# A change to a kernel

A Trainium2 kernel in raw Bass. Each change is traced through the code before it is run; then its result is given, and at the end why.

## The inputs

The reference program's inputs, by name, type and shape:

~~~text
dense_ctx: float32 [1024, 16]
ids: int32 [1024, 32]
tbl_0: float32 [1250, 64]
tbl_1: float32 [12500, 64]
tbl_2: float32 [12500, 64]
tbl_3: float32 [125000, 64]
tbl_4: float32 [125000, 64]
tbl_5: float32 [12500, 64]
tbl_6: float32 [125000, 64]
tbl_7: float32 [1250, 64]
tbl_8: float32 [1000, 64]
tbl_9: float32 [12500, 64]
tbl_10: float32 [1000, 64]
tbl_11: float32 [12500, 64]
tbl_12: float32 [1250, 64]
tbl_13: float32 [1000, 64]
tbl_14: float32 [12500, 64]
tbl_15: float32 [1250, 64]
tbl_16: float32 [1000, 64]
tbl_17: float32 [12500, 64]
tbl_18: float32 [1000, 64]
tbl_19: float32 [1250, 64]
tbl_20: float32 [1250, 64]
tbl_21: float32 [1000, 64]
tbl_22: float32 [1000, 64]
tbl_23: float32 [12500, 64]
tbl_24: float32 [1000, 64]
tbl_25: float32 [1250, 64]
tbl_26: float32 [1250, 64]
tbl_27: float32 [1250, 64]
tbl_28: float32 [1000, 64]
tbl_29: float32 [1000, 64]
tbl_30: float32 [1000, 64]
tbl_31: float32 [1000, 64]
W_top1: float32 [208, 512]
b_top1: float32 [512]
W_top2: float32 [512, 256]
b_top2: float32 [256]
W_top3: float32 [256, 1]
L0_rec_W1: float32 [128, 1024]
L0_rec_b1: float32 [128]
L0_rec_W2: float32 [128, 2048]
L0_rec_b2: float32 [128]
~~~

## The kernel

This version passes the check below.

~~~python
import concourse.bass as bass
from concourse import mybir
from contextlib import ExitStack
B = 1024
F = 32
D = 64
O = 128
H = 64
DENSE = 16
HID1, HID2 = 512, 256
M1, M2 = HID1 // 128, HID2 // 128
P = 128
CB = 8
N = CB * D
CHUNKS = B // CB
PAIRS = CHUNKS // 2
BT = B // P
GS = P // F
PAIR_GATHERS = 2 * CB // GS
ROW = B * D + 1024
SH = P // F
HALF = F // 2
REM = 2 * HALF
K1 = HALF // SH
K2 = F // SH - K1
A2 = H // F
T_NEAR = A2 * K1
T_SPLIT = T_NEAR + K2
U = 6
def build_dlrm(nc, a):
    fp32 = mybir.dt.float32
    fp32r = mybir.dt.float32r
    i32 = mybir.dt.int32
    ALU = mybir.AluOpType
    ACT = mybir.ActivationFunctionType
    ctx = ExitStack()
    with ctx:
        def sb(name, shape, dt=fp32):
            return ctx.enter_context(nc.sbuf_tensor(name, shape, dt))
        def ps(name, shape):
            return ctx.enter_context(nc.psum_tensor(name, shape, fp32))
        def sem(name):
            return ctx.enter_context(nc.semaphore(name))
        emb = nc.dram_tensor("emb_rows", [2 * F, ROW], fp32, kind="Internal")
        ids_n = sb("ids_n", [PAIRS, GS, PAIR_GATHERS, F], i32)
        ids_f = sb("ids_f", [PAIRS, PAIR_GATHERS, F * GS])
        table_row = sb("table_row", [P, 1])
        idx_all = sb("idx_all", [P, PAIR_GATHERS, PAIRS], i32)
        idx = [sb(f"idx_{s}", [P, PAIR_GATHERS], i32) for s in range(3)]
        gathered = [sb(f"gathered_{s}", [P, PAIR_GATHERS, D]) for s in range(3)]
        ident = sb("ident", [P, P])
        bias1 = sb("bias1", [P, 1])
        bias2 = sb("bias2", [P, 1])
        w1T = sb("w1T", [P, K1, O])
        w1remT = sb("w1remT", [3 * REM, 2, O], fp32r)
        w2T = sb("w2T", [P, K2, O])
        w2hi = sb("w2hi", [P, T_SPLIT, O], fp32r)
        w2lo = sb("w2lo", [P, T_SPLIT, O], fp32r)
        w16hi = sb("w16hi", [P, HALF], fp32r)
        h0 = [sb(f"h0_{s}", [P, N]) for s in range(2)]
        near = [sb(f"near_{s}", [P, K1, N]) for s in range(3)]
        far = [sb(f"far_{s}", [P, K2, N]) for s in range(2)]
        rem_a = sb("rem_a", [REM, N])
        rem_b = sb("rem_b", [REM, N])
        rem_prod = sb("rem_prod", [REM, N])
        rem_parts = sb("rem_parts", [3 * REM, N], fp32r)
        prod1 = sb("prod1", [P, K1, N])
        x1 = sb("x1", [H, N])
        x1rep = sb("x1rep", [P, A2, N])
        pnear = sb("pnear", [P, A2, K1, N])
        pfar = sb("pfar", [P, A2, K2, N])
        phi = sb("phi", [P, T_SPLIT, N], fp32r)
        plo = sb("plo", [P, T_SPLIT, N], fp32r)
        z1 = sb("z1", [P, B])
        z2 = sb("z2", [P, B])
        dense_n = sb("dense_n", [P, BT, DENSE])
        wt1a = sb("wt1a", [P, HID1])
        wt1b = sb("wt1b", [P, HID1])
        wt2 = sb("wt2", [P, HID1 // P, HID2])
        wt3 = sb("wt3", [P, HID2 // P])
        bt1 = sb("bt1", [P, HID1 // P])
        bt2 = sb("bt2", [P, HID2 // P])
        y = sb("y", [1, B])
        acc1 = [ps(f"acc1_{s}", [P, N]) for s in range(2)]
        acc2 = [ps(f"acc2_{s}", [P, N]) for s in range(2)]
        x1p = [ps(f"x1p_{s}", [P, A2 * N]) for s in range(2)]
        tp = [x1p[1][:, h * N:(h + 1) * N] for h in range(2)]
        top_acc = [acc1[0], acc1[1], tp[0], tp[1]]
        w1n = near[2][:, 0:2, :].rearrange("o a n -> o (a n)")
        w1rem = [near[2][:, 2, 3 * REM * u:3 * REM * (u + 1)] for u in range(2)]
        w2n = far[1][:, :, :].rearrange("o a n -> o (a n)")
        w1wide = prod1[:, :, :].rearrange("o a n -> o (a n)")
        w2wide = pnear[:, :, :, :].rearrange("o a k n -> o (a k n)")
        w2staged = pfar[:, 0, :, :]
        w1staged = pfar[:, 1, 0, :]
        hid1 = [pnear[:, 0, :, :], pnear[:, 1, :, :]]
        hid2 = [prod1[:, 2 * h:2 * h + 2, :] for h in range(2)]
        w1_in = sem("w1_in")
        w2_in = sem("w2_in")
        small_in = sem("small_in")
        top_in = sem("top_in")
        ids_in = sem("ids_in")
        ids_float = sem("ids_float")
        ids_turned = sem("ids_turned")
        idx_all_ready = sem("idx_all_ready")
        idx_ready = sem("idx_ready")
        lookups_begun = sem("lookups_begun")
        rows_gathered = [sem(f"rows_gathered_{s}") for s in range(3)]
        emb_stored = sem("emb_stored")
        top_zero = sem("top_zero")
        ident_zero = sem("ident_zero")
        ident_ready = sem("ident_ready")
        w1_step = sem("w1_step")
        w1_staged = sem("w1_staged")
        w1_second = sem("w1_second")
        w2_wide = sem("w2_wide")
        w2_second = sem("w2_second")
        far_staged = sem("far_staged")
        near_staged = sem("near_staged")
        part_hi = sem("part_hi")
        tp_filled = sem("tp_filled")
        tp_copied = sem("tp_copied")
        near_in = [sem(f"near_in_{s}") for s in range(3)]
        far_in = [sem(f"far_in_{s}") for s in range(2)]
        x1rep_in = sem("x1rep_in")
        x1p_ready = sem("x1p_ready")
        rem_in = sem("rem_in")
        rem_prod_ready = sem("rem_prod_ready")
        rem_hi_ready = sem("rem_hi_ready")
        rem_lo_ready = sem("rem_lo_ready")
        stores_begun = sem("stores_begun")
        copies_begun = sem("copies_begun")
        p1_ready = sem("p1_ready")
        pnear_ready = sem("pnear_ready")
        pfar_ready = sem("pfar_ready")
        hi_near_ready = sem("hi_near_ready")
        hi_far_ready = sem("hi_far_ready")
        lo_near_ready = sem("lo_near_ready")
        lo_far_ready = sem("lo_far_ready")
        hi_near_used = sem("hi_near_used")
        far_used = sem("far_used")
        lo_used = sem("lo_used")
        acc1_ready = sem("acc1_ready")
        acc2_ready = sem("acc2_ready")
        x1_ready = sem("x1_ready")
        z1_ready = sem("z1_ready")
        z2_ready = sem("z2_ready")
        dense_placed = sem("dense_placed")
        top_mm = sem("top_mm")
        top_ready = sem("top_ready")
        y_mm = sem("y_mm")
        y_ready = sem("y_ready")
        y_stored = sem("y_stored")
        GATHERS = 16 * PAIR_GATHERS
        STORES = 16 * 2
        LOADS = 16 * (1 + K1)
        SMALL_DMAS = 3
        TOP_DMAS = 7
        def diagonals(wide, shift, row0=0):
            base = wide[:, 64 * row0 + shift:64 * row0 + shift + 1]
            return bass.AP(base.tensor, base.offset, [list(base.ap[0]), [SH, K1], [65, F], [1, SH]])
        def in_tiles(staged):
            return staged.rearrange("o (k i q) -> o k i q", k=K1, i=F)
        def columns(staged):
            return [staged[:, k * P:(k + 1) * P] for k in range(K1)]
        def flat(t):
            return t.rearrange("p k o -> p (k o)")
        W1_TURN = (columns(w1staged), P)
        REM_TURN = (w1rem, 3 * REM)
        FAR_TURNS = [(columns(w2staged[:, h, :]), P) for h in range(A2)]
        NEAR_TURNS = [(columns(w2staged[:, A2 + h, :]), P) for h in range(A2)]
        DENSE_TURNS = [([dense_n[:, 4 * h + t, :] for t in range(4)], DENSE) for h in range(2)]
        N_TURNS = 2 + len(FAR_TURNS) + len(NEAR_TURNS) + len(DENSE_TURNS)
        def software_pipeline(eng, step):
            for c in range(U):
                step(c, 0, c, c)
            turns = CHUNKS // U - 1
            with eng.Fori(1, turns) as turn:
                for u in range(U):
                    step(turn * U + u, turn, u, None)
            for c in range(turns * U, CHUNKS):
                step(c, c // U, c % U, c)
        def within(at, ahead):
            return at is None or at + ahead < CHUNKS
        def begun(at):
            return at is None or at > 0
        block = ctx.enter_context(nc.Block())
        @block.gpsimd
        def _(pool):
            nc.gpsimd.memset(ident[:, :], 0.0).then_inc(ident_zero, 1)
            pool.wait_ge(ident_zero, 1)
            nc.gpsimd.affine_select(out=ident[:, :], in_=ident[:, :], compare_op=ALU.not_equal, fill=1.0,
                                    base=0, pattern=[[-1, P]], channel_multiplier=1).then_inc(ident_ready, 1)
            nc.gpsimd.memset(wt1a[0:H, :], 0.0)
            nc.gpsimd.memset(z1[0:H, :], 0.0).then_inc(top_zero, 1)
            pool.wait_ge(idx_all_ready, 1)
            def place_idx(pair, s):
                nc.gpsimd.tensor_copy(idx[s][:, :].unsqueeze(2), idx_all[:, :, bass.ds(pair, 1)]).then_inc(idx_ready, 1)
                pool.wait_ge(idx_ready, pair + 1)
                pool.sem_inc(lookups_begun, 1)
            def gather(g, s):
                nc.gpsimd.indirect_dma_start(
                    out=gathered[s][:, g, :], out_offset=None, in_=a["tables"],
                    in_offset=bass.IndirectOffsetOnAxis(ap=idx[s][:, g:g + 1], axis=0)).then_inc(rows_gathered[s], 16)
            def remainder_products(pair):
                pool.wait_ge(rem_in, 32 * pair + 32)
                pool.wait_ge(rem_lo_ready, pair)
                nc.gpsimd.tensor_tensor(rem_prod[:, :], rem_a[:, :], rem_b[:, :], ALU.mult).then_inc(rem_prod_ready, 1)
            for pair in range(3):
                place_idx(pair, pair)
                for g in range(PAIR_GATHERS):
                    gather(g, pair)
            def step(c, turn, u, at):
                pair, odd = turn * (U // 2) + u // 2, u % 2
                if within(at, 2):
                    pool.wait_ge(acc1_ready, c + 2)
                    pool.wait_ge(near_in[(u + 2) % 3], LOADS * (turn * (U // 3)) + LOADS * ((u + 2) // 3 + 1))
                    nc.gpsimd.tensor_tensor(prod1[:, :, :], near[(u + 2) % 3][:, :, :],
                                            h0[odd][:, :].unsqueeze(1).to_broadcast([P, K1, N]), ALU.mult
                                            ).then_inc(p1_ready, 1)
                if odd and within(at, 3):
                    remainder_products(pair + 2)
                if not odd and within(at, 2):
                    pool.wait_ge(rem_hi_ready, pair + 2)
                    pool.wait_ge(p1_ready, c + 3)
                    nc.gpsimd.tensor_tensor(rem_parts[2 * REM:3 * REM, :], rem_prod[:, :],
                                            rem_parts[0:REM, :].bitcast(fp32), ALU.subtract).then_inc(rem_lo_ready, 1)
                    pool.wait_ge(rem_lo_ready, pair + 2)
                if within(at, 7 - odd):
                    if not odd:
                        pool.wait_ge(emb_stored, STORES * pair + STORES)
                        place_idx(pair + 3, u // 2)
                    for g in range(2 * odd, 2 * odd + 2):
                        gather(g, u // 2)
            remainder_products(1)
            software_pipeline(pool, step)
        @block.sync
        def _(sp):
            sp.dma_start(ids_n[:, :, :, :], a["ids"].rearrange("(r q g) f -> r q g f", q=GS, g=PAIR_GATHERS)
                         ).then_inc(ids_in, 16)
            sp.dma_start(table_row[:, :], a["table_rows"]).then_inc(ids_in, 16)
            sp.dma_start(w1n, a["L0_rec_W1"]).then_inc(w1_in, 16)
            sp.dma_start(w2n, a["L0_rec_W2"]).then_inc(w2_in, 16)
            sp.dma_start(bias1[:, :], a["L0_rec_b1"].rearrange("(p one) -> p one", one=1)).then_inc(small_in, 16)
            sp.dma_start(bias2[:, :], a["L0_rec_b2"].rearrange("(p one) -> p one", one=1)).then_inc(small_in, 16)
            sp.dma_start(dense_n[:, :, :], a["dense_ctx"].rearrange("(t p) c -> p t c", p=P)).then_inc(small_in, 16)
            def load_near(col, s2, s3):
                sp.dma_start(h0[s2][:, :], bass.AP(emb, col, [[ROW, F], [0, SH], [1, N]])).then_inc(near_in[s3], 16)
                for k in range(K1):
                    src = bass.AP(emb, SH * k * ROW + col, [[ROW, F], [ROW, SH], [1, N]])
                    sp.dma_start(near[s3][:, k, :], src).then_inc(near_in[s3], 16)
            def load_far(col, s):
                for k in range(K2):
                    src = bass.AP(emb, SH * (K1 + k) * ROW + col, [[ROW, F], [ROW, SH], [1, N]])
                    sp.dma_start(far[s][:, k, :], src).then_inc(far_in[s], 16)
            def load_rem(col):
                for t, f0 in ((rem_a, 0), (rem_b, HALF)):
                    src = bass.AP(emb, f0 * ROW + col, [[ROW, HALF], [N, 2], [1, N]])
                    sp.dma_start(t[:, :], src).then_inc(rem_in, 16)
            def replicate_x1():
                for h in range(A2):
                    src = x1[F * h:F * (h + 1), :].unsqueeze(1).to_broadcast([F, SH, N])
                    sp.dma_start(x1rep[:, h, :], src).then_inc(x1rep_in, 16)
            def store_rows(pair, s, fills):
                sp.wait_ge(rows_gathered[s], GATHERS * fills)
                sp.sem_inc(stores_begun, 1)
                for f0 in (0, F):
                    dst = bass.AP(emb, f0 * ROW + pair * (2 * N), [[ROW, F], [PAIR_GATHERS * D, GS], [1, PAIR_GATHERS * D]])
                    sp.dma_start(dst, gathered[s][:, :, :]).then_inc(emb_stored, 16)
            store_rows(0, 0, 1)
            sp.wait_ge(emb_stored, STORES)
            load_rem(0)
            load_near(0, 0, 0)
            load_far(0, 0)
            load_near(N, 1, 1)
            store_rows(1, 1, 1)
            sp.wait_ge(x1_ready, 1)
            replicate_x1()
            sp.wait_ge(w2_wide, 1)
            sp.wait_ge(w2_second, 1)
            load_far(N, 1)
            sp.wait_ge(emb_stored, 2 * STORES)
            sp.wait_ge(rem_prod_ready, 1)
            load_rem(2 * N)
            sp.wait_ge(tp_copied, 2)
            sp.wait_ge(p1_ready, 1)
            load_near(2 * N, 0, 2)
            sp.wait_ge(top_zero, 1)
            sp.dma_start(wt1a[0:DENSE, :], a["W_top1"][2 * O - H:2 * O - H + DENSE, :]).then_inc(top_in, 16)
            sp.dma_start(wt1a[H:P, :], a["W_top1"][0:O - H, :]).then_inc(top_in, 16)
            sp.dma_start(wt1b[:, :], a["W_top1"][O - H:2 * O - H, :]).then_inc(top_in, 16)
            sp.dma_start(wt2[:, :, :], a["W_top2"].rearrange("(k p) n -> p k n", p=P)).then_inc(top_in, 16)
            with nc.allow_non_contiguous_dma(reason="short columns of biases"):
                sp.dma_start(wt3[:, :], a["W_top3"].rearrange("(k p) one -> p (k one)", p=P)).then_inc(top_in, 16)
                sp.dma_start(bt1[:, :], a["b_top1"].rearrange("(k p) -> p k", p=P)).then_inc(top_in, 16)
                sp.dma_start(bt2[:, :], a["b_top2"].rearrange("(k p) -> p k", p=P)).then_inc(top_in, 16)
            def step(c, turn, u, at):
                pair, odd = turn * (U // 2) + u // 2, u % 2
                if within(at, 1):
                    sp.wait_ge(x1_ready, c + 2)
                    sp.sem_inc(copies_begun, 1)
                    sp.wait_ge(x1p_ready, c + 1)
                    replicate_x1()
                if odd and within(at, 3):
                    sp.wait_ge(emb_stored, STORES * pair + 3 * STORES)
                    sp.wait_ge(rem_prod_ready, pair + 2)
                    load_rem((c + 3) * N)
                if within(at, 3):
                    sp.wait_ge(pnear_ready, c + 1)
                    sp.wait_ge(p1_ready, c + 2)
                    load_near((c + 3) * N, 1 - odd, u % 3)
                if within(at, 2):
                    sp.wait_ge(pfar_ready, c + 1)
                    load_far((c + 2) * N, odd)
                if not odd and within(at, 5):
                    store_rows(pair + 2, (u // 2 + 2) % 3, turn + (u // 2 + 2) // 3 + 1)
            software_pipeline(sp, step)
            sp.wait_ge(y_ready, 2)
            sp.dma_start(a["out"].rearrange("b one -> one b"), y[:, :]).then_inc(y_stored, 16)
            sp.wait_ge(y_stored, 16)
        @block.vector
        def _(dve):
            dve.wait_ge(ids_in, 32)
            nc.vector.tensor_copy(ids_f[:, :, :].rearrange("r g (f q) -> r g f q", q=GS),
                                  ids_n[:, :, :, :].rearrange("r q g f -> r g f q")).then_inc(ids_float, 1)
            dve.wait_ge(ids_turned, 1)
            nc.vector.tensor_scalar(idx_all[:, :, :], tp[0][:, 0:PAIR_GATHERS * PAIRS].rearrange(
                "p (g r) -> p g r", g=PAIR_GATHERS), table_row[:, :], None, ALU.add).then_inc(idx_all_ready, 1)
            dve.wait_ge(w1_in, 16)
            w1im = w1n.rearrange("o (i m) -> o i m", i=F)
            w1mi = w1n.rearrange("o (m i) -> o i m", i=F)
            wide1 = w1wide.rearrange("o (i m) -> o i m", m=2 * F)
            nc.vector.tensor_tensor(wide1[:, :, 0:F], w1im, w1mi, ALU.add)
            nc.vector.tensor_tensor(wide1[:, :, F:2 * F], w1im, w1mi, ALU.add)
            for u in range(2):
                last = nc.vector.memset(w1rem[u], 0.0)
            last.then_inc(w1_step, 1)
            dve.wait_ge(w1_step, 1)
            nc.vector.tensor_copy(w1wide[:, 0:65 * (F - 1) + 1:65], w1n[:, 0:(F + 1) * (F - 1) + 1:F + 1]).then_inc(w1_step, 1)
            w16 = w1wide[:, HALF:HALF + 65 * (HALF - 1) + 1:65]
            nc.vector.tensor_copy(w16hi[:, :], w16).then_inc(w1_step, 1)
            dve.wait_ge(w1_step, 3)
            nc.vector.tensor_copy(in_tiles(w1staged), diagonals(w1wide, 0)).then_inc(w1_staged, 1)
            for u in range(2):
                hi0, lo1, hi2 = (w1rem[u][:, b * REM + u:(b + 1) * REM:2] for b in range(3))
                nc.vector.tensor_copy(hi0, w16hi[:, :].bitcast(fp32))
                nc.vector.tensor_tensor(lo1, w16, w16hi[:, :].bitcast(fp32), ALU.subtract)
                last = nc.vector.tensor_copy(hi2, w16hi[:, :].bitcast(fp32))
            last.then_inc(w1_second, 1)
            dve.wait_ge(w2_in, 16)
            wide2 = w2wide.rearrange("o (h m) -> o h m", m=2 * F)
            nc.vector.tensor_copy(wide2[:, :, 0:F], w2n.rearrange("o (h m) -> o h m", m=F)).then_inc(w2_wide, 1)
            dve.wait_ge(w2_wide, 1)
            dve.wait_ge(w2_second, 1)
            for h in range(A2):
                last = nc.vector.tensor_copy(in_tiles(w2staged[:, h, :]), diagonals(w2wide, SH * K1, F * h))
            last.then_inc(far_staged, 1)
            dve.wait_ge(tp_filled, 1)
            nc.vector.tensor_copy(flat(w1T[:, :, :]), tp[0][:, 0:K1 * P]).then_inc(tp_copied, 1)
            dve.wait_ge(tp_filled, 2)
            nc.vector.tensor_copy(flat(w1remT[:, :, :]), tp[1][0:3 * REM, 0:2 * P]).then_inc(tp_copied, 1)
            dve.wait_ge(tp_filled, 3)
            nc.vector.tensor_copy(flat(w2T[:, :, :]), tp[0][:, :]).then_inc(tp_copied, 1)
            for h in range(T_SPLIT // K1):
                hi, lo = (flat(w[:, K1 * h:K1 * (h + 1), :]) for w in (w2hi, w2lo))
                dve.wait_ge(tp_filled, 4 + h)
                nc.vector.tensor_copy(hi, tp[1 - h % 2][:, :]).then_inc(part_hi, 1)
                dve.wait_ge(part_hi, h + 1)
                nc.vector.tensor_tensor(lo, tp[1 - h % 2][:, :], hi.bitcast(fp32), ALU.subtract).then_inc(tp_copied, 1)
            dve.wait_ge(top_zero, 1)
            for h in range(2):
                dve.wait_ge(tp_filled, 7 + h)
                last = nc.vector.tensor_copy(z1[0:DENSE, h * N:(h + 1) * N], tp[h][0:DENSE, :])
                last.then_inc(tp_copied, 1)
            last = None
            def products1(s):
                dve.wait_ge(near_in[s], LOADS)
                nc.vector.tensor_tensor(prod1[:, :, :], near[s][:, :, :],
                                        h0[s][:, :].unsqueeze(1).to_broadcast([P, K1, N]), ALU.mult).then_inc(p1_ready, 1)
            dve.wait_ge(rem_in, 32)
            nc.vector.tensor_tensor(rem_prod[:, :], rem_a[:, :], rem_b[:, :], ALU.mult).then_inc(rem_prod_ready, 1)
            dve.wait_ge(rem_hi_ready, 1)
            nc.vector.tensor_tensor(rem_parts[2 * REM:3 * REM, :], rem_prod[:, :],
                                    rem_parts[0:REM, :].bitcast(fp32), ALU.subtract).then_inc(rem_lo_ready, 1)
            products1(0)
            dve.wait_ge(acc1_ready, 1)
            products1(1)
            def products2(out, h0part, s, k):
                return nc.vector.tensor_tensor(
                    out, h0part.unsqueeze(1).to_broadcast([P, A2, k, N]),
                    x1p[s][:, :].rearrange("p (a n) -> p a n", a=A2).unsqueeze(2).to_broadcast([P, A2, k, N]), ALU.mult)
            def low(parts, whole):
                return nc.vector.tensor_tensor(plo[:, parts, :], whole.rearrange("p a k n -> p (a k) n"),
                                               phi[:, parts, :].bitcast(fp32), ALU.subtract)
            def step(c, turn, u, at):
                odd = u % 2
                dve.wait_ge(x1p_ready, c + 1)
                dve.wait_ge(near_in[u % 3], LOADS * (turn * (U // 3)) + LOADS * (u // 3 + 1))
                if begun(at):
                    dve.wait_ge(lo_near_ready, c)
                products2(pnear[:, :, :, :], near[u % 3][:, :, :], odd, K1).then_inc(pnear_ready, 1)
                dve.wait_ge(far_in[odd], 16 * K2 * (turn * (U // 2)) + 16 * K2 * (u // 2 + 1))
                if begun(at):
                    dve.wait_ge(lo_far_ready, c)
                    dve.wait_ge(far_used, c)
                products2(pfar[:, :, :, :], far[odd][:, :, :], odd, K2).then_inc(pfar_ready, 1)
                dve.wait_ge(hi_near_ready, c + 1)
                if begun(at):
                    dve.wait_ge(lo_used, c)
                low(slice(0, T_NEAR), pnear[:, :, :, :]).then_inc(lo_near_ready, 1)
                dve.wait_ge(hi_far_ready, c + 1)
                low(slice(T_NEAR, T_SPLIT), pfar[:, 0:1, :, :]).then_inc(lo_far_ready, 1)
            software_pipeline(dve, step)
        @block.tensor
        def _(pe):
            pe.wait_ge(ident_ready, 1)
            pe.wait_ge(ids_float, 1)
            for g in range(PAIR_GATHERS):
                mm = nc.tensor.transpose(tp[0][:, g * PAIRS:(g + 1) * PAIRS], ids_f[:, g, :],
                                         ident[0:PAIRS, 0:PAIRS])
            mm.then_inc(ids_turned, 1)
            pe.wait_ge(idx_all_ready, 1)
            def turn(n, sources, rows):
                if n >= 2:
                    pe.wait_ge(tp_copied, n - 1)
                for k, src in enumerate(sources):
                    mm = nc.tensor.transpose(tp[n % 2][0:rows, k * P:(k + 1) * P], src, ident[:, :])
                mm.then_inc(tp_filled, 1)
            pe.wait_ge(w1_staged, 1)
            turn(0, *W1_TURN)
            pe.wait_ge(w1_second, 1)
            turn(1, *REM_TURN)
            pe.wait_ge(far_staged, 1)
            turn(2, *FAR_TURNS[1])
            pe.wait_ge(near_staged, 1)
            for h in range(A2):
                turn(3 + h, *NEAR_TURNS[h])
            turn(5, *FAR_TURNS[0])
            pe.wait_ge(small_in, 16 * SMALL_DMAS)
            for h in range(2):
                turn(6 + h, *DENSE_TURNS[h])
            def layer1(s):
                for k in range(K1):
                    nc.tensor.matmul(acc1[s][:, :], w1T[:, k, :], prod1[:, k, :], start=(k == 0), stop=False)
                nc.tensor.matmul(acc1[s][:, :], w1remT[:, s, :], rem_parts[:, :],
                                 start=False, stop=True).then_inc(acc1_ready, 1)
            def high(s, parts):
                for t in parts:
                    nc.tensor.matmul(acc2[s][:, :], w2lo[:, t, :], phi[:, t, :], start=(t == 0), stop=False)
                    mm = nc.tensor.matmul(acc2[s][:, :], w2hi[:, t, :], phi[:, t, :], start=False, stop=(t == T_SPLIT - 1))
                return mm
            def low(s, parts):
                for t in parts:
                    mm = nc.tensor.matmul(acc2[s][:, :], w2hi[:, t, :], plo[:, t, :], start=False, stop=False)
                return mm
            def whole(s):
                for k in range(K2):
                    mm = nc.tensor.matmul(acc2[s][:, :], w2T[:, k, :], pfar[:, 1, k, :], start=False, stop=False)
                return mm
            pe.wait_ge(rem_lo_ready, 1)
            for c in range(2):
                pe.wait_ge(p1_ready, c + 1)
                layer1(c)
            def step(c, turn, u, at):
                pair, odd = turn * (U // 2) + u // 2, u % 2
                pe.wait_ge(hi_near_ready, c + 1)
                if at is None or at >= 2:
                    pe.wait_ge(z2_ready, c - 1)
                high(odd, range(0, T_NEAR)).then_inc(hi_near_used, 1)
                if within(at, 2):
                    pe.wait_ge(p1_ready, c + 3)
                    pe.wait_ge(rem_lo_ready, pair + 2)
                    pe.wait_ge(z1_ready, c + 1)
                    layer1(odd)
                pe.wait_ge(pfar_ready, c + 1)
                whole(odd).then_inc(far_used, 1)
                pe.wait_ge(lo_near_ready, c + 1)
                low(odd, range(0, T_NEAR))
                pe.wait_ge(lo_far_ready, c + 1)
                low(odd, range(T_NEAR, T_SPLIT)).then_inc(lo_used, 1)
                pe.wait_ge(hi_far_ready, c + 1)
                high(odd, range(T_NEAR, T_SPLIT)).then_inc(acc2_ready, 1)
            software_pipeline(pe, step)
            pe.wait_ge(top_in, 16 * TOP_DMAS)
            pe.wait_ge(tp_copied, N_TURNS)
            pe.wait_ge(z1_ready, CHUNKS)
            for h in range(2):
                cols = slice(h * N, (h + 1) * N)
                pe.wait_ge(z2_ready, (h + 1) * CHUNKS // 2)
                for m in range(M1):
                    n, mc = h * M1 + m, slice(m * P, (m + 1) * P)
                    if n >= len(top_acc):
                        pe.wait_ge(top_ready, n - len(top_acc) + 1)
                    acc = top_acc[n % len(top_acc)]
                    nc.tensor.matmul(acc[:, :], wt1a[:, mc], z1[:, cols], start=True, stop=False)
                    nc.tensor.matmul(acc[:, :], wt1b[:, mc], z2[:, cols], start=False, stop=True).then_inc(top_mm, 1)
            for h in range(2):
                for m in range(M2):
                    n = 2 * M1 + h * M2 + m
                    pe.wait_ge(top_ready, max((h + 1) * M1, n - len(top_acc) + 1))
                    for k in range(M1):
                        mm = nc.tensor.matmul(top_acc[n % len(top_acc)][:, :], wt2[:, k, m * P:(m + 1) * P],
                                              hid1[h][:, k, :], start=(k == 0), stop=(k == M1 - 1))
                    mm.then_inc(top_mm, 1)
            for h in range(2):
                pe.wait_ge(top_ready, 2 * M1 + (h + 1) * M2)
                for k in range(M2):
                    mm = nc.tensor.matmul(acc2[h][0:1, :], wt3[:, k:k + 1], hid2[h][:, k, :],
                                          start=(k == 0), stop=(k == M2 - 1))
                mm.then_inc(y_mm, 1)
        @block.scalar
        def _(act):
            def relu_sums(acc, bias, rows, z, c, ready):
                for b in range(CB):
                    cols = slice(b * D, (b + 1) * D)
                    ins = nc.scalar.activation(acc[rows, cols], acc[rows, cols], ACT.Relu, bias=bias[rows, :],
                                               accum_out=z[rows, bass.ds(c * CB + b, 1)])
                ins.then_inc(ready, 1)
            def hidden1(s):
                nc.scalar.activation(x1[:, :], acc1[s][0:H, :], ACT.Relu, bias=bias1[0:H, :]).then_inc(x1_ready, 1)
            def direct1(c, s):
                relu_sums(acc1[s], bias1, slice(H, P), z1, c, z1_ready)
            def direct2(c, s):
                act.wait_ge(acc2_ready, c + 1)
                relu_sums(acc2[s], bias2, slice(0, P), z2, c, z2_ready)
            def remainder_hi(pair):
                act.wait_ge(rem_prod_ready, pair + 1)
                nc.scalar.copy(rem_parts[0:REM, :], rem_prod[:, :])
                nc.scalar.copy(rem_parts[REM:2 * REM, :], rem_prod[:, :]).then_inc(rem_hi_ready, 1)
            act.wait_ge(ident_ready, 1)
            nc.scalar.activation(y[0:1, 0:1], ident[0:1, 0:1], ACT.Relu)
            act.wait_ge(w2_in, 16)
            nc.scalar.copy(w2wide.rearrange("o (h m) -> o h m", m=2 * F)[:, :, F:2 * F],
                           w2n.rearrange("o (h m) -> o h m", m=F)).then_inc(w2_second, 1)
            act.wait_ge(w2_second, 1)
            act.wait_ge(w2_wide, 1)
            for h in range(A2):
                last = nc.scalar.copy(in_tiles(w2staged[:, A2 + h, :]), diagonals(w2wide, 0, F * h))
            last.then_inc(near_staged, 1)
            remainder_hi(0)
            act.wait_ge(small_in, 16 * SMALL_DMAS)
            act.wait_ge(acc1_ready, 1)
            hidden1(0)
            direct1(0, 0)
            def copy_x1rep(s):
                nc.scalar.copy(x1p[s][:, :], x1rep[:, :, :].rearrange("p a n -> p (a n)")).then_inc(x1p_ready, 1)
            act.wait_ge(x1rep_in, 16 * A2)
            copy_x1rep(0)
            def step(c, turn, u, at):
                pair, odd = turn * (U // 2) + u // 2, u % 2
                if within(at, 1):
                    act.wait_ge(acc1_ready, c + 2)
                    act.wait_ge(x1rep_in, 16 * A2 * c + 16 * A2)
                    hidden1(1 - odd)
                if not odd and within(at, 2):
                    remainder_hi(pair + 1)
                act.wait_ge(pnear_ready, c + 1)
                if begun(at):
                    act.wait_ge(hi_near_used, c)
                nc.scalar.copy(phi[:, 0:T_NEAR, :], pnear[:, :, :, :].rearrange("p a k n -> p (a k) n")).then_inc(hi_near_ready, 1)
                if within(at, 1):
                    act.wait_ge(x1rep_in, 16 * A2 * c + 32 * A2)
                    if begun(at):
                        act.wait_ge(pfar_ready, c)
                    else:
                        act.wait_ge(tp_copied, N_TURNS)
                    copy_x1rep(1 - odd)
                act.wait_ge(pfar_ready, c + 1)
                if begun(at):
                    act.wait_ge(acc2_ready, c)
                nc.scalar.copy(phi[:, T_NEAR:T_SPLIT, :], pfar[:, 0, :, :]).then_inc(hi_far_ready, 1)
                if begun(at):
                    direct2(c - 1, 1 - odd)
                if within(at, 1):
                    direct1(c + 1, 1 - odd)
            software_pipeline(act, step)
            direct2(CHUNKS - 1, 1)
            act.wait_ge(top_in, 16 * TOP_DMAS)
            for layer, (ms, bias, hid) in enumerate(((M1, bt1, hid1), (M2, bt2, hid2))):
                for h in range(2):
                    for m in range(ms):
                        n = layer * 2 * M1 + h * ms + m
                        act.wait_ge(top_mm, n + 1)
                        nc.scalar.activation(hid[h][:, m, :], top_acc[n % len(top_acc)][:, :], ACT.Relu,
                                             bias=bias[:, m:m + 1]).then_inc(top_ready, 1)
            for h in range(2):
                act.wait_ge(y_mm, h + 1)
                nc.scalar.copy(y[0:1, h * N:(h + 1) * N], acc2[h][0:1, :]).then_inc(y_ready, 1)
def kernel(**inputs):
    import numpy as _np
    import concourse.bacc as _bacc
    from concourse import mybir as _mybir
    from concourse.bass_utils import run_bass_kernel_spmd as _run
    nc = _bacc.Bacc("TRN2", target_bir_lowering=False, num_devices=1)
    tables = [_np.asarray(inputs.pop(f"tbl_{f}")) for f in range(F)]
    first_row = _np.cumsum([0] + [t.shape[0] for t in tables[:-1]])
    inputs["tables"] = _np.concatenate(tables, axis=0)
    inputs["table_rows"] = _np.repeat(first_row.astype(_np.float32), GS)[:, None]
    arrays, aps = {}, {}
    for name, value in inputs.items():
        v = _np.ascontiguousarray(value)
        arrays[f"in_{name}"] = v
        aps[name] = nc.dram_tensor(f"in_{name}", v.shape, _mybir.dt.from_np(v.dtype), kind="ExternalInput").ap()
    aps["out"] = nc.dram_tensor("out_y", (B, 1), _mybir.dt.float32, kind="ExternalOutput").ap()
    build_dlrm(nc, aps)
    r = _run(nc, [arrays], core_ids=[0])
    return r.results[0]["out_y"]
~~~

## The check

Each version is built for the chip and then run in the instruction-level simulator with its race detector on. The run must end, and the outputs must be finite and agree with the reference within bounds. A version can fail by a data race, a semaphore race, a deadlock, NaN or inf, wrong values, a read of memory that it has not written, or a refusal by the build. The simulator fills memory that was never written with NaN and refuses most reads of bytes that still belong to an earlier tile.

## Change 1, to the kernel above

~~~diff
--- before.py
+++ after.py
@@ -25,7 +25,9 @@
 K2 = F // SH - K1
 A2 = H // F
 T_NEAR = A2 * K1
-T_SPLIT = T_NEAR + K2
+T_DMA = 2
+T_SPLIT = T_NEAR + K2 + 1
+T_WHOLE = T_NEAR + A2 * K2 - T_SPLIT
 U = 6
 def build_dlrm(nc, a):
     fp32 = mybir.dt.float32
@@ -53,7 +55,7 @@
         bias2 = sb("bias2", [P, 1])
         w1T = sb("w1T", [P, K1, O])
         w1remT = sb("w1remT", [3 * REM, 2, O], fp32r)
-        w2T = sb("w2T", [P, K2, O])
+        w2T = sb("w2T", [P, T_WHOLE, O])
         w2hi = sb("w2hi", [P, T_SPLIT, O], fp32r)
         w2lo = sb("w2lo", [P, T_SPLIT, O], fp32r)
         w16hi = sb("w16hi", [P, HALF], fp32r)
@@ -64,7 +66,7 @@
         rem_b = sb("rem_b", [REM, N])
         rem_prod = sb("rem_prod", [REM, N])
         rem_parts = sb("rem_parts", [3 * REM, N], fp32r)
-        prod1 = sb("prod1", [P, K1, N])
+        prod1 = [sb(f"prod1_{s}", [P, K1, N]) for s in range(2)]
         x1 = sb("x1", [H, N])
         x1rep = sb("x1rep", [P, A2, N])
         pnear = sb("pnear", [P, A2, K1, N])
@@ -89,12 +91,12 @@
         w1n = near[2][:, 0:2, :].rearrange("o a n -> o (a n)")
         w1rem = [near[2][:, 2, 3 * REM * u:3 * REM * (u + 1)] for u in range(2)]
         w2n = far[1][:, :, :].rearrange("o a n -> o (a n)")
-        w1wide = prod1[:, :, :].rearrange("o a n -> o (a n)")
+        w1wide = prod1[0][:, :, :].rearrange("o a n -> o (a n)")
         w2wide = pnear[:, :, :, :].rearrange("o a k n -> o (a k n)")
         w2staged = pfar[:, 0, :, :]
         w1staged = pfar[:, 1, 0, :]
         hid1 = [pnear[:, 0, :, :], pnear[:, 1, :, :]]
-        hid2 = [prod1[:, 2 * h:2 * h + 2, :] for h in range(2)]
+        hid2 = [prod1[0][:, 2 * h:2 * h + 2, :] for h in range(2)]
         w1_in = sem("w1_in")
         w2_in = sem("w2_in")
         small_in = sem("small_in")
@@ -133,6 +135,11 @@
         p1_ready = sem("p1_ready")
         pnear_ready = sem("pnear_ready")
         pfar_ready = sem("pfar_ready")
+        hi_dma_ready = sem("hi_dma_ready")
+        minus_ready = sem("minus_ready")
+        lo_begun = sem("lo_begun")
+        lo_dma_in = sem("lo_dma_in")
+        lo_dma_used = sem("lo_dma_used")
         hi_near_ready = sem("hi_near_ready")
         hi_far_ready = sem("hi_far_ready")
         lo_near_ready = sem("lo_near_ready")
@@ -206,6 +213,11 @@
                 pool.wait_ge(rem_in, 32 * pair + 32)
                 pool.wait_ge(rem_lo_ready, pair)
                 nc.gpsimd.tensor_tensor(rem_prod[:, :], rem_a[:, :], rem_b[:, :], ALU.mult).then_inc(rem_prod_ready, 1)
+            def low_parts(c):
+                pool.wait_ge(minus_ready, c + 1)
+                pool.sem_inc(lo_begun, 1)
+                nc.gpsimd.dma_start(plo[:, 0:T_DMA, :], pnear[:, 0, 0:T_DMA, :], accum_op=ALU.add
+                                    ).then_inc(lo_dma_in, 16)
             for pair in range(3):
                 place_idx(pair, pair)
                 for g in range(PAIR_GATHERS):
@@ -213,11 +225,12 @@
             def step(c, turn, u, at):
                 pair, odd = turn * (U // 2) + u // 2, u % 2
                 if within(at, 2):
-                    pool.wait_ge(acc1_ready, c + 2)
+                    pool.wait_ge(acc1_ready, c + 1)
                     pool.wait_ge(near_in[(u + 2) % 3], LOADS * (turn * (U // 3)) + LOADS * ((u + 2) // 3 + 1))
-                    nc.gpsimd.tensor_tensor(prod1[:, :, :], near[(u + 2) % 3][:, :, :],
+                    nc.gpsimd.tensor_tensor(prod1[odd][:, :, :], near[(u + 2) % 3][:, :, :],
                                             h0[odd][:, :].unsqueeze(1).to_broadcast([P, K1, N]), ALU.mult
                                             ).then_inc(p1_ready, 1)
+                low_parts(c)
                 if odd and within(at, 3):
                     remainder_products(pair + 2)
                 if not odd and within(at, 2):
@@ -301,19 +314,20 @@
                     sp.sem_inc(copies_begun, 1)
                     sp.wait_ge(x1p_ready, c + 1)
                     replicate_x1()
-                if odd and within(at, 3):
-                    sp.wait_ge(emb_stored, STORES * pair + 3 * STORES)
-                    sp.wait_ge(rem_prod_ready, pair + 2)
-                    load_rem((c + 3) * N)
                 if within(at, 3):
                     sp.wait_ge(pnear_ready, c + 1)
                     sp.wait_ge(p1_ready, c + 2)
                     load_near((c + 3) * N, 1 - odd, u % 3)
+                if not odd and within(at, 5):
+                    store_rows(pair + 2, (u // 2 + 2) % 3, turn + (u // 2 + 2) // 3 + 1)
                 if within(at, 2):
                     sp.wait_ge(pfar_ready, c + 1)
                     load_far((c + 2) * N, odd)
                 if not odd and within(at, 5):
-                    store_rows(pair + 2, (u // 2 + 2) % 3, turn + (u // 2 + 2) // 3 + 1)
+                    sp.wait_ge(emb_stored, STORES * pair + 3 * STORES)
+                    sp.sem_inc(stores_begun, 1)
+                    sp.wait_ge(rem_prod_ready, pair + 2)
+                    load_rem((c + 4) * N)
             software_pipeline(sp, step)
             sp.wait_ge(y_ready, 2)
             sp.dma_start(a["out"].rearrange("b one -> one b"), y[:, :]).then_inc(y_stored, 16)
@@ -359,14 +373,18 @@
             nc.vector.tensor_copy(flat(w1T[:, :, :]), tp[0][:, 0:K1 * P]).then_inc(tp_copied, 1)
             dve.wait_ge(tp_filled, 2)
             nc.vector.tensor_copy(flat(w1remT[:, :, :]), tp[1][0:3 * REM, 0:2 * P]).then_inc(tp_copied, 1)
-            dve.wait_ge(tp_filled, 3)
-            nc.vector.tensor_copy(flat(w2T[:, :, :]), tp[0][:, :]).then_inc(tp_copied, 1)
-            for h in range(T_SPLIT // K1):
-                hi, lo = (flat(w[:, K1 * h:K1 * (h + 1), :]) for w in (w2hi, w2lo))
-                dve.wait_ge(tp_filled, 4 + h)
-                nc.vector.tensor_copy(hi, tp[1 - h % 2][:, :]).then_inc(part_hi, 1)
-                dve.wait_ge(part_hi, h + 1)
-                nc.vector.tensor_tensor(lo, tp[1 - h % 2][:, :], hi.bitcast(fp32), ALU.subtract).then_inc(tp_copied, 1)
+            T_FAR = T_NEAR + K2
+            for n, tiles in enumerate((range(T_FAR, T_SPLIT), range(0, K1), range(K1, T_NEAR), range(T_NEAR, T_FAR))):
+                turned = tp[n % 2][:, 0:len(tiles) * O]
+                dve.wait_ge(tp_filled, 3 + n)
+                if n == 0:
+                    last = nc.vector.tensor_copy(flat(w2T[:, :, :]), tp[0][:, len(tiles) * O:K2 * O])
+                if tiles:
+                    hi, lo = (flat(w[:, tiles.start:tiles.stop, :]) for w in (w2hi, w2lo))
+                    nc.vector.tensor_copy(hi, turned).then_inc(part_hi, 1)
+                    dve.wait_ge(part_hi, n + 1)
+                    last = nc.vector.tensor_tensor(lo, turned, hi.bitcast(fp32), ALU.subtract)
+                last.then_inc(tp_copied, 1)
             dve.wait_ge(top_zero, 1)
             for h in range(2):
                 dve.wait_ge(tp_filled, 7 + h)
@@ -375,7 +393,7 @@
             last = None
             def products1(s):
                 dve.wait_ge(near_in[s], LOADS)
-                nc.vector.tensor_tensor(prod1[:, :, :], near[s][:, :, :],
+                nc.vector.tensor_tensor(prod1[s][:, :, :], near[s][:, :, :],
                                         h0[s][:, :].unsqueeze(1).to_broadcast([P, K1, N]), ALU.mult).then_inc(p1_ready, 1)
             dve.wait_ge(rem_in, 32)
             nc.vector.tensor_tensor(rem_prod[:, :], rem_a[:, :], rem_b[:, :], ALU.mult).then_inc(rem_prod_ready, 1)
@@ -383,14 +401,13 @@
             nc.vector.tensor_tensor(rem_parts[2 * REM:3 * REM, :], rem_prod[:, :],
                                     rem_parts[0:REM, :].bitcast(fp32), ALU.subtract).then_inc(rem_lo_ready, 1)
             products1(0)
-            dve.wait_ge(acc1_ready, 1)
             products1(1)
             def products2(out, h0part, s, k):
                 return nc.vector.tensor_tensor(
                     out, h0part.unsqueeze(1).to_broadcast([P, A2, k, N]),
                     x1p[s][:, :].rearrange("p (a n) -> p a n", a=A2).unsqueeze(2).to_broadcast([P, A2, k, N]), ALU.mult)
             def low(parts, whole):
-                return nc.vector.tensor_tensor(plo[:, parts, :], whole.rearrange("p a k n -> p (a k) n"),
+                return nc.vector.tensor_tensor(plo[:, parts, :], whole,
                                                phi[:, parts, :].bitcast(fp32), ALU.subtract)
             def step(c, turn, u, at):
                 odd = u % 2
@@ -398,6 +415,7 @@
                 dve.wait_ge(near_in[u % 3], LOADS * (turn * (U // 3)) + LOADS * (u // 3 + 1))
                 if begun(at):
                     dve.wait_ge(lo_near_ready, c)
+                    dve.wait_ge(lo_dma_in, 16 * c)
                 products2(pnear[:, :, :, :], near[u % 3][:, :, :], odd, K1).then_inc(pnear_ready, 1)
                 dve.wait_ge(far_in[odd], 16 * K2 * (turn * (U // 2)) + 16 * K2 * (u // 2 + 1))
                 if begun(at):
@@ -407,9 +425,9 @@
                 dve.wait_ge(hi_near_ready, c + 1)
                 if begun(at):
                     dve.wait_ge(lo_used, c)
-                low(slice(0, T_NEAR), pnear[:, :, :, :]).then_inc(lo_near_ready, 1)
+                low(slice(T_DMA, T_NEAR), pnear[:, :, :, :].rearrange("p a k n -> p (a k) n")[:, T_DMA:T_NEAR, :]).then_inc(lo_near_ready, 1)
                 dve.wait_ge(hi_far_ready, c + 1)
-                low(slice(T_NEAR, T_SPLIT), pfar[:, 0:1, :, :]).then_inc(lo_far_ready, 1)
+                low(slice(T_NEAR, T_SPLIT), pfar[:, :, :, :].rearrange("p a k n -> p (a k) n")[:, 0:T_SPLIT - T_NEAR, :]).then_inc(lo_far_ready, 1)
             software_pipeline(dve, step)
         @block.tensor
         def _(pe):
@@ -441,7 +459,7 @@
                 turn(6 + h, *DENSE_TURNS[h])
             def layer1(s):
                 for k in range(K1):
-                    nc.tensor.matmul(acc1[s][:, :], w1T[:, k, :], prod1[:, k, :], start=(k == 0), stop=False)
+                    nc.tensor.matmul(acc1[s][:, :], w1T[:, k, :], prod1[s][:, k, :], start=(k == 0), stop=False)
                 nc.tensor.matmul(acc1[s][:, :], w1remT[:, s, :], rem_parts[:, :],
                                  start=False, stop=True).then_inc(acc1_ready, 1)
             def high(s, parts):
@@ -454,8 +472,8 @@
                     mm = nc.tensor.matmul(acc2[s][:, :], w2hi[:, t, :], plo[:, t, :], start=False, stop=False)
                 return mm
             def whole(s):
-                for k in range(K2):
-                    mm = nc.tensor.matmul(acc2[s][:, :], w2T[:, k, :], pfar[:, 1, k, :], start=False, stop=False)
+                for k in range(T_WHOLE):
+                    mm = nc.tensor.matmul(acc2[s][:, :], w2T[:, k, :], pfar[:, 1, K2 - T_WHOLE + k, :], start=False, stop=False)
                 return mm
             pe.wait_ge(rem_lo_ready, 1)
             for c in range(2):
@@ -463,10 +481,12 @@
                 layer1(c)
             def step(c, turn, u, at):
                 pair, odd = turn * (U // 2) + u // 2, u % 2
-                pe.wait_ge(hi_near_ready, c + 1)
+                pe.wait_ge(hi_dma_ready, c + 1)
                 if at is None or at >= 2:
                     pe.wait_ge(z2_ready, c - 1)
-                high(odd, range(0, T_NEAR)).then_inc(hi_near_used, 1)
+                high(odd, range(0, T_DMA))
+                pe.wait_ge(hi_near_ready, c + 1)
+                high(odd, range(T_DMA, T_NEAR)).then_inc(hi_near_used, 1)
                 if within(at, 2):
                     pe.wait_ge(p1_ready, c + 3)
                     pe.wait_ge(rem_lo_ready, pair + 2)
@@ -474,8 +494,10 @@
                     layer1(odd)
                 pe.wait_ge(pfar_ready, c + 1)
                 whole(odd).then_inc(far_used, 1)
+                pe.wait_ge(lo_dma_in, 16 * c + 16)
+                low(odd, range(0, T_DMA)).then_inc(lo_dma_used, 1)
                 pe.wait_ge(lo_near_ready, c + 1)
-                low(odd, range(0, T_NEAR))
+                low(odd, range(T_DMA, T_NEAR))
                 pe.wait_ge(lo_far_ready, c + 1)
                 low(odd, range(T_NEAR, T_SPLIT)).then_inc(lo_used, 1)
                 pe.wait_ge(hi_far_ready, c + 1)
@@ -557,7 +579,12 @@
                 act.wait_ge(pnear_ready, c + 1)
                 if begun(at):
                     act.wait_ge(hi_near_used, c)
-                nc.scalar.copy(phi[:, 0:T_NEAR, :], pnear[:, :, :, :].rearrange("p a k n -> p (a k) n")).then_inc(hi_near_ready, 1)
+                products = pnear[:, :, :, :].rearrange("p a k n -> p (a k) n")
+                nc.scalar.copy(phi[:, 0:T_DMA, :], products[:, 0:T_DMA, :]).then_inc(hi_dma_ready, 1)
+                if begun(at):
+                    act.wait_ge(lo_dma_used, c)
+                nc.scalar.activation(plo[:, 0:T_DMA, :], products[:, 0:T_DMA, :], ACT.Copy, scale=-1.0).then_inc(minus_ready, 1)
+                nc.scalar.copy(phi[:, T_DMA:T_NEAR, :], products[:, T_DMA:T_NEAR, :]).then_inc(hi_near_ready, 1)
                 if within(at, 1):
                     act.wait_ge(x1rep_in, 16 * A2 * c + 32 * A2)
                     if begun(at):
@@ -568,7 +595,7 @@
                 act.wait_ge(pfar_ready, c + 1)
                 if begun(at):
                     act.wait_ge(acc2_ready, c)
-                nc.scalar.copy(phi[:, T_NEAR:T_SPLIT, :], pfar[:, 0, :, :]).then_inc(hi_far_ready, 1)
+                nc.scalar.copy(phi[:, T_NEAR:T_SPLIT, :], pfar[:, :, :, :].rearrange("p a k n -> p (a k) n")[:, 0:T_SPLIT - T_NEAR, :]).then_inc(hi_far_ready, 1)
                 if begun(at):
                     direct2(c - 1, 1 - odd)
                 if within(at, 1):
~~~

### Trace

1. The hunks, in order.
- Constants: `T_DMA = 2`, `T_SPLIT` 12 to 13, `T_WHOLE` = 8 + 8 - 13 = 3.
- `w2T` goes to 3 tiles, and `w2hi`, `w2lo`, `phi` and `plo` to 13.
- `prod1` becomes two buffers; `w1wide` and `hid2` alias `prod1[0]`.
- Five new semaphores appear.
- Pool: `low_parts` (accumulating DMA into `plo[:, 0:2]`), `acc1_ready` wait `c + 2` to `c + 1`, output `prod1[odd]`.
- SP: `load_rem` moves from the odd to the even step, and `store_rows` moves before `load_far`.
- DVE: setup loop over split tiles, `products1` into `prod1[s]`, `acc1_ready` wait removed, `lo_dma_in` wait added, narrower `low`.
- PE: `prod1[s]`, three whole tiles, `high` and `low` split at tile 2.
- ACT: three instructions for the near part (`phi` 0:2, `plo` 0:2 with scale -1, `phi` 2:8), and five far tiles.

2. Does SBUF still fit? Bytes per partition:
- ids, table row and idx: 2048+2048+4+1024+48 = 5172.
- gathered 3072, ident 512, biases 8: 8764.
- w1T 2048, w1remT 1024, w2T 1536, w2hi+w2lo 13312, w16hi 64: 26748.
- h0 4096, near 24576, far 16384, four rem buffers 8192: 79996.
- prod1 16384, x1 2048, x1rep 4096, pnear and pfar 32768: 135292.
- phi and plo 53248, z1 and z2 8192, dense 512: 197244.
- wt1a, wt1b and wt2 8192, small columns 32, y 4096: 209564.

The limit is about 208 KiB. That leaves about 3,200 bytes, and rounding the few tiny tensors up costs some hundreds at most. It fits.

3. Do the weight tiles line up? Turn 2 puts `FAR_TURNS[1]` in `tp[0]`. At n=0, `tiles` is range(12, 13), `turned` is columns 0:128, and `w2T` takes 128:512, which is 3 tiles. n=1 and n=2 take tiles 0:4 and 4:8 from turns 3 and 4 (`tp[1]`, `tp[0]`). n=3 takes 8:12 from turn 5 in `tp[1]`. `tp_filled` waits are 3 to 6, `part_hi` waits are 1 to 4, and `tp_copied` reaches 2 + 4 + 2 = 8 = `N_TURNS`. In `whole`, `pfar[:, 1, 1 + k]` for k 0..2 meets these weights, while flat `pfar` tile 4 is `[1, 0]`, matching tile 12. Values agree.

4. Is the DMA legal and exact? `plo[:, 0:T_DMA, :]` holds the rounded -x, so adding x gives x - hi. Accumulation and a cast into fp32r are SWDGE features in the Trainium skill's DMA page, and `nc.gpsimd.dma_start` is that path. Both sides are SBUF, [128, 2, 512]. The skill does not say whether both features combine in one DMA, so some build risk stays. The ACT operands are SBUF with an immediate scale, which is legal.

5. Is the read-modify-write protected? At c=0, ACT writes `plo` 0:2 and gives `minus_ready` 1. Pool issues the DMA, and PE waits for `lo_dma_in` 16 before `low(odd, range(0, T_DMA))` gives `lo_dma_used` 1. At c=1, ACT waits for `lo_dma_used` 1 before rewriting `plo`. DVE waits for `lo_dma_in` 16 before overwriting `pnear`. The DMA of c+1 needs `minus_ready` c+2, which needs `lo_dma_used` c+1, so one DMA at a time is in flight and 16c+16 is unambiguous. At c=127 the `pnear` read ends before `acc2_ready` 128, which precedes the writes to `hid1`. DVE's slices 2:8 and 8:13 are disjoint from 0:2 and stay behind `lo_used`.

6. `phi` reuse: `hi_near_used` follows `high(odd, range(T_DMA, T_NEAR))`, and matmuls complete in program order, so it covers 0:2 as well. The far five tiles wait for `acc2_ready` c and `pfar_ready` c+1. Both sides are covered.

7. Does the moved `load_rem` outrun its stores? At c=0 it waits for `emb_stored` 96 and `rem_prod_ready` 2, then loads column 4N, pair 2. The old step 1 loaded (1+3)N, the same. At odd c, `load_near` of chunk c+3 in pair+2 follows the even step's wait for pair+3 stores. At c=122 that wait is for 64 stores, enough for c=124, which loads chunk 127. Each store batch is waited for before the next, so Pool's lower `emb_stored` wait stays clean.

8. Could the engines block in a ring? SP step 2p waits for gathers and for the product from Pool step 2p-1. That needs `minus_ready` 2p from ACT step 2p-1, which needs `lo_dma_used` 2p-1 from PE step 2p-2. PE step 2p-2 needs `rem_lo_ready` from Pool step 2p-2, whose `low_parts` needs only PE step 2p-3. The x1 copy comes from SP step 2p-2. Every edge leads backward, so no ring forms.

9. Are the double-buffered `prod1` bytes protected? Pool step c writes `prod1[odd]` with chunk c+2; its last reader is `layer1` of chunk c, covered by `pool.wait_ge(acc1_ready, c + 1)`. The bytes are guarded. The relaxed wait, however, also ordered something else: increments of `p1_ready`.

10. Who increments `p1_ready`? DVE does so twice, in `products1(0)` and `products1(1)`; Pool does from chunk 2 on. PE's prologue waits `pe.wait_ge(p1_ready, c + 1)` for 1, then 2, before reading `prod1[1]`. The former Pool step 0 waited for `acc1_ready` 2, which PE reaches only after `p1_ready` 2, hence after both DVE increments. The new step 0 waits for `acc1_ready` 1, which implies only `products1(0)`.

11. Does another wait restore that order? Pool's second wait is `near_in[2]` at 80. SP issued that load after `p1_ready` 1, `tp_copied` 2, `x1_ready` 1 (from `acc1_ready` 1), `w2_wide`, `w2_second` and `rem_prod_ready` 1. None follows `products1(1)`. Pool's `remainder_products(1)` waits for `rem_in` 64 and `rem_lo_ready` 1, and DVE raises the latter before either product. `low_parts(0)` comes after Pool's increment. `products1(1)` itself waits only for `near_in[1]`. So if DVE is late, Pool's chunk 2 product can take `p1_ready` from 1 to 2.

12. Consequence: PE's wait for 2 can be met by DVE's or by Pool's increment. In the second case `layer1(1)` reads `prod1[1]` while DVE still writes it. SP's step 0 wait for `p1_ready` 2 has the same ambiguity, guarding `h0[1]` before its reload. In usual timing DVE is far ahead, so values would come out right, but no edge states it.

13. Weighing: the accumulating path, weights, space and progress hold. The DMA's dtype combination is a lesser build risk. The unordered DVE and Pool increments of `p1_ready` are structural and lie in the prologue, the first thing a race detector would meet. The forecast is a semaphore race on `p1_ready`, with a race on `prod1[1]` as its shadow.

Verdict before the run: it fails with a semaphore race (chance of passing: 14 in 100).

### Result

The version failed with a semaphore race.

~~~text
SemaphoreRace: Pool (I-110) increments semaphore 140:p1_ready from 2 to 3 and is not ordered after PE (I-1637)'s wait for it >= 2, which can be met by DVE (I-1252) (incremented it to 2) and also by this update: on hardware the wait may pass after either.
~~~

## Trying a fix

Steps 10 to 12 found this. The message's Pool I-110 is chunk 2's product in step 0, raising `p1_ready` from 2 to 3. PE I-1637 is the prologue wait for 2, and DVE I-1252 is `products1(1)`. Pool's product must follow both DVE increments, so it must itself wait for them.

~~~diff
--- before.py
+++ after.py
@@ -227,4 +227,5 @@
                 if within(at, 2):
                     pool.wait_ge(acc1_ready, c + 1)
+                    pool.wait_ge(p1_ready, c + 2)
                     pool.wait_ge(near_in[(u + 2) % 3], LOADS * (turn * (U // 3)) + LOADS * ((u + 2) // 3 + 1))
                     nc.gpsimd.tensor_tensor(prod1[odd][:, :, :], near[(u + 2) % 3][:, :, :],
~~~

At c = 0 Pool waits for both DVE increments, so its own follows everything that the PE and SP waits for 2 count. Later it waits only for its own earlier products, and the looser `acc1_ready` wait stays. DVE's two products need nothing from Pool's step 0, so no ring forms. No count or space changes. The remaining risk is a second fault in the new accumulating DMA, its order or its rounding, which the early stop hid. Chance of passing: 82 in 100.

The patched version passed the check.

The pass confirms the reported order for the build and the simulator; the patched version was not run on a chip. The patch cures the fault and keeps both `prod1` buffers. Its price is the overlap of Pool's first product with `products1(1)`, and later a wait for Pool's own previous product. "must itself wait for them" is too strong: waiting for `acc1_ready` 2 at step 0 would carry the same order.

## Why change 1 failed

The rule behind the message: an increment that a `>=` wait does not count, but that could meet it in place of one that it counts, must be ordered after that wait, or after the increments that the wait counted. Before the change, `acc1_ready` 2 at Pool's step 0 gave this order, because PE raises it in `layer1(1)`, behind its own wait in the prologue.

On a chip, a DVE late by a whole load and product would let PE read `prod1[1]` half written: possible harm, improbable in timing, not run.

The trace in hindsight. The forecast was right, and by the reported cause. Steps 10 and 11 decided it, and both hold.

One clause of step 12 misleads: SP's step 0 wait for `p1_ready` 2 cannot let the reload of `h0[1]` start early, whichever increment meets it. SP first waits for `pnear_ready` 1, which DVE raises after `products1(1)` in its in-order queue, so both DVE increments and the read of `h0[1]` come before the reload. Recounted: 209564 bytes used and about 3,200 left, `N_TURNS` 8, `near_in[2]` 80, `rem_in` 64.

The patched version's pass settles, for the build and simulator, step 4's doubt about accumulation with an fp32r destination, and bears out steps 2, 7 and 8 on space, `load_rem` and the ring. Step 12's further hazard, on `prod1[1]`, is real and is not named by the message. It is absent from the patched version, since Pool's increment now follows both of DVE's.

To carry over. When double buffering lets a wait be relaxed, check besides the buffer whether that wait also ordered increments of a semaphore shared by two engines, especially at the first step where the writer changes from one engine to the other.
